# A change to a kernel

A Trainium2 kernel in raw Bass. Each change is traced through the code before it is run; then its result is given, and at the end why.

## The inputs

From the reference program:

~~~python
kernel_name = 'mk_audio_tower_d1_tok_audfeat512_r4_ba0586'
~~~

The reference program's inputs, by name, type and shape:

~~~text
x: float32 [16, 8008, 1]
L0_tok_W: float32 [128, 64]
L0_tok_pos_embed: float32 [1, 250, 128]
L0_attn_A: float32 [2, 128, 16]
L0_attn_D_skip: float32 [2, 128]
L0_attn_WB: float32 [2, 128, 16]
L0_attn_bB: float32 [2, 16]
L0_attn_WC: float32 [2, 128, 16]
L0_attn_bC: float32 [2, 16]
L0_attn_Wdt: float32 [2, 128, 128]
L0_attn_bdt: float32 [2, 128]
L0_attn_Wlin: float32 [2, 128, 128]
L0_attn_blin: float32 [2, 128]
L0_attn_Wdec: float32 [128, 128]
L0_attn_bdec: float32 [128]
L0_ffn_Wr: float32 [128, 8]
L0_ffn_br: float32 [8]
L0_ffn_W1: float32 [8, 128, 512]
L0_ffn_b1: float32 [8, 512]
L0_ffn_W2: float32 [8, 512, 128]
L0_ffn_b2: float32 [8, 128]
~~~

## The kernel

This version passes the check below. Parts that the changes do not touch are left out, as marked.

~~~python
import numpy as np
import concourse.bass as bass
from concourse import mybir
from contextlib import ExitStack
SEQS, LENGTH, CHANNELS, STATES, LAYERS = 16, 249, 128, 16, 2
PATCH, STRIDE = 64, 32
EXPERTS, HIDDEN, TOP = 8, 512, 2
PER_TILE = 2
# ... lines 9 to 14 stand in the diff
CHUNK = 125
CHUNK_AT = [0, 125, 249, 373]
FCH = HIDDEN // 128
EPS = 1e-5
def audio_tower(nc, x_rows, w_tok, pos, a_cols, w_dt, w_b, w_c, w_lin, w_dec, vecs, w_r, b_r, w_1, b_1, w_2, b_2,
                spread, gather, eye, earlier, out):
    f32, f32r = mybir.dt.float32, mybir.dt.float32r
    ALU, ACT, AX = mybir.AluOpType, mybir.ActivationFunctionType, mybir.AxisListType
    with ExitStack() as ctx:
        def sb(name, shape, dt=f32):
            return ctx.enter_context(nc.sbuf_tensor(name, shape, dt))
        def sem(name):
            return ctx.enter_context(nc.semaphore(name))
        rows = sb("rows", [PATCH, SEQS, LENGTH])
        wtok = sb("wtok", [PATCH, CHANNELS])
        pos2 = sb("pos2", [128, PER_TILE, LENGTH])
        acol = sb("acol", [128, LAYERS, GROUPS])
        wdt = sb("wdt", [128, LAYERS, 128])
        wb16 = sb("wb16", [128, LAYERS, STATES])
        wc16 = sb("wc16", [128, LAYERS, STATES])
        wb = sb("wb", [128, LAYERS, STATES, GCH])
        wc = sb("wc", [128, LAYERS, STATES, GCH])
        wlin = sb("wlin", [128, LAYERS, 128])
        wdec = sb("wdec", [128, 128])
        NV = 14
        vec = sb("vec", [128, NV])
        bdt, bbr, bcr, dsk, bln = (lambda l, k=k: vec[:, 2 * k + l:2 * k + l + 1] for k in range(5))
        bdec, epsc, zero, one = (vec[:, 10 + k:11 + k] for k in range(4))
        spread_in = sb("spread_in", [128, 8, 128])
        spreadr = sb("spreadr", [128, 8, 128], f32r)
        gath = sb("gath", [128, 4, 32])
        mean_w = sb("mean_w", [128, 128])
        ident = sb("ident", [128, 128])
        earl = sb("earl", [128, EXPERTS, EXPERTS])
        wr = sb("wr", [128, EXPERTS])
        brr = sb("brr", [128, EXPERTS])
        w1 = sb("w1", [128, EXPERTS, HIDDEN])
        b1 = sb("b1", [128, EXPERTS, FCH])
# ... lines 53 to 59 stand in the diff
        S_dx = [sb(f"S_dx{p}", [128, 2, TOK], f32r) for p in range(2)]
# ... lines 61 to 67 stand in the diff
        zexp = sb("zexp", [128, TOK])
        dt = sb("dt", [128, TOK])
        dx = sb("dx", [128, TOK])
        dt_hi, dt_lo, dx_hi, dx_lo = (sb(n, [128, TOK], f32r) for n in ("dt_hi", "dt_lo", "dx_hi", "dx_lo"))
        cen = sb("cen", [128, TOK])
        sq = sb("sq", [128, TOK])
        rstd = sb("rstd", [128, TOK])
        xn = sb("xn", [128, TOK])
        cen_h = sb("cen_h", [128, TOK])
        hid = [[sb(f"hid{k}{c}", [128, TOK]) for c in range(FCH)] for k in range(2)]
        prob = sb("prob", [CHUNK, 4, EXPERTS])
        lmax = sb("lmax", [CHUNK, 4])
        lsum = sb("lsum", [CHUNK, 4])
        lrec = sb("lrec", [CHUNK, 4])
        gt = sb("gt", [CHUNK, 4, EXPERTS, EXPERTS])
        eq = sb("eq", [CHUNK, 4, EXPERTS, EXPERTS])
        rank = sb("rank", [CHUNK, 4, EXPERTS])
        gate = sb("gate", [CHUNK, 4, EXPERTS])
        gateT = sb("gateT", [EXPERTS, 4, CHUNK])
        acc = sb("acc", [CHUNK, 4, 128])
        psum = ctx.enter_context(nc.psum_tensor("psum", [128, 8 * BANK], f32))
        def bank(k, n=TOK, p=128):
            return psum[0:p, k * BANK:k * BANK + n]
        DT, DX, NSUM, POST, PRE = 0, 2, 5, 6, 7
        param_in, tok_in, moe_in = sem("param_in"), sem("tok_in"), sem("moe_in")
        consts = sem("consts")
# ... lines 94 to 104 stand in the diff
        m_mean, m_cen, m_sq, m_var, m_ln, m_rstd, m_xn = (sem("m_" + n) for n in ("mean", "cen", "sq", "var", "ln", "rstd", "xn"))
        logit_done, shift_done, pexp_done, gate_step, gate_done = (sem(n) for n in ("logit_done", "shift_done", "pexp_done", "gate_step", "gate_done"))
        gateT_done, gateT_ready, init_done, init_ready = (sem(n) for n in ("gateT_done", "gateT_ready", "init_done", "init_ready"))
# ... lines 108 to 133 stand in the diff
                             (acol[:], a_cols), (pos2[:, 0, :], pos), (pos2[:, 1, :], pos), (spread_in[:], spread),
                             (gath[:], gather), (wlin[:], w_lin), (wdec[:], w_dec), (ident[:], eye), (earl[:], earlier),
                             (wr[:], w_r), (brr[:], b_r), (b2[:], b_2)):
                sp.dma_start(dst, src).then_inc(param_in, 16)
# ... lines 138 to 147 stand in the diff
                    sp.dma_start(S[par][64:128, 1, :].bitcast(f32), hi[64:128, :].bitcast(f32)).then_inc(s_in, 16)
                    sp.wait_ge(lo_done, lo_x)
# ... lines 150 to 158 stand in the diff
                sp.wait_ge(comb_done, tile_end)
                for k in range(4):
                    skip_rows = int(CHUNK_AT[k] < CHUNK * k)
                    n = CHUNK - skip_rows
                    sp.dma_start(out[bass.ds(row + CHUNK_AT[k] + skip_rows, n), :],
                                 acc[skip_rows:CHUNK, k, :]).then_inc(out_done, 16)
# ... lines 165 to 291 stand in the diff
                nc.scalar.activation(sq[:], cen[:], ACT.Square).then_inc(m_sq, 1)
                act.wait_ge(m_var, t + 1)
                nc.scalar.activation(rstd[:], bank(7), ACT.Ln, bias=epsc).then_inc(m_ln, 1)
                act.wait_ge(m_ln, t + 1)
                nc.scalar.activation(rstd[:], rstd[:], ACT.Exp, scale=-0.5).then_inc(m_rstd, 1)
                act.wait_ge(shift_done, t + 1)
                nc.scalar.activation(prob[:], prob[:], ACT.Exp).then_inc(pexp_done, 1)
                for e in range(EXPERTS):
                    for f in range(FCH):
                        act.wait_ge(up_done, t * 32 + 4 * e + f + 1)
                        if e >= 2:
                            act.wait_ge(down_done, t * EXPERTS + e - 1)
                        nc.scalar.activation(hid[e % 2][f][:], bank(f), ACT.Relu,
                                             bias=b1[:, e, f:f + 1]).then_inc(hid_done, 1)
                    if e == 0:
                        act.wait_ge(gateT_done, t + 1)
                        nc.scalar.copy(gateT[:].rearrange("e k p -> e (k p)"), bank(7, 4 * CHUNK, EXPERTS)).then_inc(gateT_ready, 1)
                        act.wait_ge(init_done, t + 1)
                        nc.scalar.copy(acc[:].rearrange("p k d -> p (k d)"), bank(6, 512, CHUNK)).then_inc(init_ready, 1)
                act.wait_ge(out_done, (t + 1) * 64)
        @block.vector
        def _(dve):
            nc.vector.memset(mean_w[:], 1.0 / CHANNELS).then_inc(consts, 1)
# ... lines 315 to 401 stand in the diff
                nc.vector.tensor_tensor(cen[:], tile_of(hT, t), bank(7), ALU.subtract).then_inc(m_cen, 1)
                nc.vector.tensor_copy(cen_h[:], tile_of(hT, t)).then_inc(m_h, 1)
                dve.wait_ge(m_rstd, t + 1)
                nc.vector.tensor_tensor(xn[:], cen[:], rstd[:], ALU.mult).then_inc(m_xn, 1)
                dve.wait_ge(logit_done, t + 1)
                lg = bank(7, 4 * EXPERTS, CHUNK).rearrange("p (k e) -> p k e", k=4)
                steps = [0]
                STEPS = 9
                def link(ins):
                    steps[0] += 1
                    ins.then_inc(gate_step, 1)
                    dve.wait_ge(gate_step, t * STEPS + steps[0])
                link(nc.vector.tensor_tensor(prob[:], lg, brr[0:CHUNK, :].unsqueeze(1).to_broadcast([CHUNK, 4, EXPERTS]), ALU.add))
                link(nc.vector.tensor_reduce(lmax[:], prob[:], AX.X, ALU.max))
                nc.vector.tensor_tensor(prob[:], prob[:], lmax[:].unsqueeze(2).to_broadcast([CHUNK, 4, EXPERTS]),
                                        ALU.subtract).then_inc(shift_done, 1)
                dve.wait_ge(pexp_done, t + 1)
                link(nc.vector.tensor_reduce(lsum[:], prob[:], AX.X, ALU.add))
                link(nc.vector.reciprocal(lrec[:], lsum[:]))
                link(nc.vector.tensor_tensor(prob[:], prob[:], lrec[:].unsqueeze(2).to_broadcast([CHUNK, 4, EXPERTS]), ALU.mult))
                other, own = prob[:].unsqueeze(2).to_broadcast(wide), prob[:].unsqueeze(3).to_broadcast(wide)
                nc.vector.tensor_tensor(gt[:], other, own, ALU.is_gt)
                link(nc.vector.tensor_tensor(eq[:], other, own, ALU.is_equal))
                for k in range(4):
                    ins = nc.vector.tensor_tensor(eq[:, k, :, :], eq[:, k, :, :], earl[0:CHUNK, :, :], ALU.mult)
                link(ins)
                link(nc.vector.tensor_tensor(gt[:], gt[:], eq[:], ALU.add))
                link(nc.vector.tensor_reduce(rank[:], gt[:], AX.X, ALU.add))
                nc.vector.scalar_tensor_tensor(out=gate[:], in0=rank[:], scalar=TOP - 0.5, in1=prob[:], op0=ALU.is_lt,
                                               op1=ALU.mult).then_inc(gate_done, 1)
                assert steps[0] == STEPS
                dve.wait_ge(init_ready, t + 1)
                dve.wait_ge(gate_done, t + 1)
                for e in range(EXPERTS):
                    dve.wait_ge(down_done, t * EXPERTS + e + 1)
                    if e:
                        dve.wait_ge(comb_done, t * EXPERTS + e)
                    for k in range(4):
                        ins = nc.vector.scalar_tensor_tensor(
                            out=acc[:, k, :], in0=psum[0:CHUNK, (4 + e % 2) * BANK + 128 * k:(4 + e % 2) * BANK + 128 * k + 128],
                            scalar=gate[:, k, e:e + 1], in1=acc[:, k, :], op0=ALU.mult, op1=ALU.add)
                    ins.then_inc(comb_done, 1)
# ... lines 444 to 543 stand in the diff
                def up(e):
                    for f in range(FCH):
                        if e:
                            pe.wait_ge(hid_done, t * 32 + 4 * e + f - 3)
                        nc.tensor.matmul(bank(f), w1[:, e, 128 * f:128 * f + 128], xn[:], start=True,
                                         stop=True).then_inc(up_done, 1)
                def down(e):
                    pe.wait_ge(hid_done, t * 32 + 4 * e + 4)
                    if e >= 2:
                        pe.wait_ge(comb_done, t * EXPERTS + e - 1)
                    for k in range(4):
                        for f in range(FCH):
                            ins = nc.tensor.matmul(
                                psum[0:CHUNK, (4 + e % 2) * BANK + 128 * k:(4 + e % 2) * BANK + 128 * k + 128],
                                hid[e % 2][f][:, CHUNK_AT[k]:CHUNK_AT[k] + CHUNK], w2[:, e, f, :],
                                start=(f == 0), stop=(f == FCH - 1))
                    ins.then_inc(down_done, 1)
                nc.tensor.matmul(bank(7), mean_w[:], tile_of(hT, t), start=True, stop=True).then_inc(m_mean, 1)
                pe.wait_ge(m_sq, t + 1)
                nc.tensor.matmul(bank(7), mean_w[:], sq[:], start=True, stop=True).then_inc(m_var, 1)
                pe.wait_ge(m_xn, t + 1)
                for k in range(4):
                    ins = nc.tensor.matmul(psum[0:CHUNK, 7 * BANK + 8 * k:7 * BANK + 8 * k + 8],
                                           xn[:, CHUNK_AT[k]:CHUNK_AT[k] + CHUNK], wr[:], start=True, stop=True)
                ins.then_inc(logit_done, 1)
                up(0)
                pe.wait_ge(gate_done, t + 1)
                for k in range(4):
                    ins = nc.tensor.transpose(psum[0:EXPERTS, 7 * BANK + CHUNK * k:7 * BANK + CHUNK * (k + 1)],
                                              gate[:, k, :], ident[0:CHUNK, 0:CHUNK])
                ins.then_inc(gateT_done, 1)
                pe.wait_ge(gateT_ready, t + 1)
                pe.wait_ge(m_h, t + 1)
                for k in range(4):
                    dst = psum[0:CHUNK, 6 * BANK + 128 * k:6 * BANK + 128 * k + 128]
                    nc.tensor.matmul(dst, cen_h[:, CHUNK_AT[k]:CHUNK_AT[k] + CHUNK], ident[:], start=True, stop=False)
                    ins = nc.tensor.matmul(dst, gateT[:, k, :], b2[:], start=False, stop=True)
                ins.then_inc(init_done, 1)
# ... lines 582 to 587 left out
def kernel(**inputs):
    import concourse.bacc as bacc
    from concourse.bass_utils import run_bass_kernel_spmd
    g = {k: np.asarray(v) for k, v in inputs.items()}
    c = np.ascontiguousarray
    at = lambda n: g["L0_attn_" + n]
    fn = lambda n: g["L0_ffn_" + n]
    samples = (LENGTH + 1) * STRIDE
    cols = [at("bdt").T, np.repeat(at("bB"), GCH, axis=1).T, np.repeat(at("bC"), GCH, axis=1).T, at("D_skip").T, at("blin").T,
            at("bdec")[:, None], np.full((128, 1), EPS, np.float32), np.zeros((128, 1), np.float32), np.ones((128, 1), np.float32)]
# ... lines 598 to 605 left out
    arrays = {
        "x_rows": g["x"][:, :samples, 0].reshape(SEQS, LENGTH + 1, STRIDE).transpose(2, 0, 1),
        "w_tok": g["L0_tok_W"].T,
        "pos": g["L0_tok_pos_embed"][0, :LENGTH].T,
        "a_cols": at("A").reshape(LAYERS, GROUPS, GCH, STATES).transpose(3, 2, 0, 1).reshape(128, LAYERS, GROUPS),
        "w_dt": at("Wdt").transpose(1, 0, 2), "w_b": at("WB").transpose(1, 0, 2), "w_c": at("WC").transpose(1, 0, 2),
        "w_lin": at("Wlin").transpose(1, 0, 2), "w_dec": at("Wdec"),
# ... lines 613 to 618 left out
    arrays = {k: c(v) for k, v in arrays.items()}
    nc = bacc.Bacc("TRN2", target_bir_lowering=False, num_devices=1)
    args = [nc.dram_tensor(k, v.shape, mybir.dt.from_np(v.dtype), kind="ExternalInput").ap() for k, v in arrays.items()]
    out = nc.dram_tensor("out", (TOKENS, CHANNELS), mybir.dt.float32, kind="ExternalOutput").ap()
    audio_tower(nc, *args, out)
    r = run_bass_kernel_spmd(nc, [arrays], core_ids=[0])
    return r.results[0]["out"].reshape(SEQS, LENGTH, CHANNELS)
~~~

## The check

Each version is built for the chip and then run in the instruction-level simulator with its race detector on. The run must end, and the outputs must be finite and agree with the reference within bounds. A version can fail by a data race, a semaphore race, a deadlock, NaN or inf, wrong values, a read of memory that it has not written, or a refusal by the build. The simulator fills memory that was never written with NaN and refuses most reads of bytes that still belong to an earlier tile.

## Change 1, to the kernel above

~~~diff
--- before.py
+++ after.py
@@ -9,6 +9,7 @@
 TOK = PER_TILE * LENGTH
 TILES = SEQS // PER_TILE
 TOKENS = SEQS * LENGTH
+SLOTS = TILES * LAYERS
 GROUPS = CHANNELS // (128 // STATES)
 GCH = CHANNELS // GROUPS
 BANK = 512
@@ -53,7 +54,7 @@
         w2 = sb("w2", [128, EXPERTS, FCH, 128])
         b2 = sb("b2", [EXPERTS, 128])
         hT = sb("hT", [128, TILES * TOK])
-        Y = [[sb(f"Y{p}{l}", [128, TOK]) for l in range(LAYERS)] for p in range(2)]
+        Y = [sb(f"Y{l}", [128, TOK]) for l in range(LAYERS)]
         B = [sb(f"B{p}", [128, TOK]) for p in range(2)]
         C = [sb(f"C{p}", [128, TOK]) for p in range(2)]
         S_dt = [sb(f"S_dt{p}", [128, 2, TOK], f32r) for p in range(2)]
@@ -61,7 +62,8 @@
         decay = [sb(f"decay{k}", [128, PER_TILE, LENGTH]) for k in range(4)]
         state = [sb(f"state{k}", [128, TOK]) for k in range(4)]
         hc = [sb(f"hc{k}", [128, TOK]) for k in range(8)]
-        skip = sb("skip", [128, TOK])
+        cen_w = sb("cen_w", [128, 128])
+        dskip = sb("dskip", [128, LAYERS, 128])
         act_y = sb("act_y", [128, TOK])
         lin1 = sb("lin1", [128, TOK])
         zpre = sb("zpre", [128, TOK])
@@ -94,11 +96,12 @@
         rep_dt, rep_dx = sem("rep_dt"), sem("rep_dx")
         exp_done, b_done, scan_done = sem("exp_done"), sem("b_done"), sem("scan_done")
         hc_done, nsum_done = sem("hc_done"), sem("nsum_done")
-        skip_done, relu_done, lin_done, linb_done = sem("skip_done"), sem("relu_done"), sem("lin_done"), sem("linb_done")
+        diag_done, abs_done, zexp_done, zlog_done = (sem(n) for n in ("diag_done", "abs_done", "zexp_done", "zlog_done"))
+        relu_done, lin_done, linb_done = sem("relu_done"), sem("lin_done"), sem("linb_done")
         dec_done, resid_done = sem("dec_done"), sem("resid_done")
-        tok_done, h_done, mean_done, cen_done = sem("tok_done"), sem("h_done"), sem("mean_done"), sem("cen_done")
+        tok_done, h_done, cenm_done, cen_done = sem("tok_done"), sem("h_done"), sem("cenm_done"), sem("cen_done")
         sq_done, var_done, ln_done, rstd_done, y0_done = (sem(n) for n in ("sq_done", "var_done", "ln_done", "rstd_done", "y0_done"))
-        wdt_done, z_done, soft_done, dt_done, dx_done = (sem(n) for n in ("wdt_done", "z_done", "soft_done", "dt_done", "dx_done"))
+        wdt_done, z_done, dt_done, dx_done = (sem(n) for n in ("wdt_done", "z_done", "dt_done", "dx_done"))
         hi_done, dtlo_done, dxlo_done, s_in = sem("hi_done"), sem("dtlo_done"), sem("dxlo_done"), sem("s_in")
         wb_done, b_ready, wc_done, c_ready = (sem(n) for n in ("wb_done", "b_ready", "wc_done", "c_ready"))
         m_h = sem("m_h")
@@ -108,26 +111,34 @@
         up_done, hid_done, down_done, comb_done, out_done = (sem(n) for n in ("up_done", "hid_done", "down_done", "comb_done", "out_done"))
         block = ctx.enter_context(nc.Block())
         def run_slots(engine, slot):
-            slot(0, 0)
-            with engine.Fori(0, TILES // 2 - 1) as q:
-                for c in (1, 2, 3):
-                    slot(q, c)
-                slot(q + 1, 0)
-            for c in (1, 2, 3):
-                slot(TILES // 2 - 1, c)
-        def starts(q):
-            return isinstance(q, int) and q == 0
+            slot(0, layer=0, after=None, project=(1, 0, 2), late=True, embed=1)
+            slot(1, layer=0, after=(0, 0), project=(2, 1, 1), late=True, embed=2)
+            slot(2, layer=1, after=(1, 0), project=(3, 0, 3), late=False, embed=None)
+            with engine.Fori(2, TILES - 1) as t:
+                slot(2 * t - 1, layer=0, after=(t - 2, 1), project=(2 * t, 1, 2 * t - 2), late=False, embed=t + 1)
+                slot(2 * t, layer=1, after=(t, 0), project=(2 * t + 1, 0, t + 2), late=False, embed=None)
+            h = 2 * TILES - 3
+            slot(h, layer=0, after=(TILES - 3, 1), project=(h + 1, 1, h - 1), late=False, embed=None)
+            slot(h + 1, layer=1, after=(TILES - 1, 0), project=(h + 2, 1, h + 1), late=True, embed=None)
+            slot(h + 2, layer=1, after=(TILES - 2, 1), project=None, late=False, embed=None)
+        def parity_of(h, layer):
+            return h % 2 if isinstance(h, int) else 1 - layer
         def group(i):
             return (i % 4) * 4 + i // 4
-        def posted_tile(q, c):
-            return 2 * q - 1 if c == 0 else 2 * q
-        def prepared_tile(q, c):
-            return 2 * q + 1 if c == 0 else 2 * q + 2
-        def last(q, c):
-            return isinstance(q, int) and q == TILES // 2 - 1 and c == 3
         def tile_of(tensor, t):
             return tensor[:, bass.ds(t * TOK, TOK)]
+        def early(x, n):
+            return isinstance(x, int) and x < n
+        def place(late):
+            p = 9 if late else 0
+            e = 0 if late else 5
+            at = dict(wdt=p, z=p + 1, wb=p + 1, abs=p + 2, b=p + 2, wc=p + 2, exp=p + 3, ln=p + 4, c=p + 4, dt=p + 5,
+                      dx=p + 6, dt_hi=p + 6, dt_lo=p + 7, dx_hi=p + 8, dx_lo=p + 9,
+                      sum3=2, relu=4, diag=6, lin=7, lin_b=8, dec=10, resid=12,
+                      tok=e, h=e + 1, cenm=e + 2, cen=e + 3, sq=e + 4, var=e + 5, lnv=e + 7, rstd=e + 8, normal=e + 9)
+            return {k: min(v, GROUPS - 1) for k, v in at.items()}
         PARAM_DMAS = 17
+        CONSTS = 2 + 4 + 1 + 2 * LAYERS + LAYERS
         @block.sync
         def _(sp):
             for dst, src in ((wtok[:], w_tok), (wdt[:], w_dt), (wb16[:], w_b), (wc16[:], w_c), (vec[:], vecs),
@@ -138,10 +149,9 @@
             sp.dma_start(w1[:], w_1).then_inc(moe_in, 16)
             sp.dma_start(w2[:], w_2).then_inc(moe_in, 16)
             sp.dma_start(b1[:], b_1).then_inc(moe_in, 16)
-            def value(x):
-                return x if isinstance(x, int) else sp.snap(x)
             def place_split(x, par):
-                first_hi, second_hi, lo_x = value(2 * x + 1), value(2 * x + 2), value(x + 1)
+                first_hi, second_hi, lo_x = ((2 * x + 1, 2 * x + 2, x + 1) if isinstance(x, int) else
+                                             (sp.snap(2 * x + 1), sp.snap(2 * x + 2), sp.snap(x + 1)))
                 for n, (S, hi, lo, lo_done) in enumerate(((S_dt, dt_hi, dt_lo, dtlo_done), (S_dx, dx_hi, dx_lo, dxlo_done))):
                     sp.wait_ge(hi_done, (first_hi, second_hi)[n])
                     sp.dma_start(S[par][0:64, 0, :].bitcast(f32), hi[0:64, :].bitcast(f32)).then_inc(s_in, 16)
@@ -150,9 +160,9 @@
                     sp.dma_start(S[par][64:128, 0, :].bitcast(f32), lo[0:64, :].bitcast(f32)).then_inc(s_in, 16)
                     sp.dma_start(S[par][0:64, 1, :].bitcast(f32), lo[64:128, :].bitcast(f32)).then_inc(s_in, 16)
             place_split(0, 0)
-            def slot(q, c):
-                if not last(q, c):
-                    place_split(4 * q + c + 1, (c + 1) % 2)
+            def slot(h, layer, after, project, late, embed):
+                if project:
+                    place_split(project[0], 1 - parity_of(h, layer))
             run_slots(sp, slot)
             with sp.Fori(0, TILES) as t:
                 tile_end, row = sp.snap((t + 1) * EXPERTS), sp.snap(t * TOK)
@@ -165,127 +175,157 @@
             sp.wait_ge(out_done, TILES * 4 * 16)
         @block.gpsimd
         def _(pool):
-            half = LENGTH + 1
             pool.dma_start(rows[0:STRIDE, :, :], x_rows[:, :, 0:LENGTH]).then_inc(tok_in, 16)
-            pool.dma_start(rows[STRIDE:PATCH, :, :], x_rows[:, :, 1:half]).then_inc(tok_in, 16)
-            def split(x, par, layer):
-                y = Y[par][layer]
-                pool.wait_ge(dt_done, x + 1)
-                if not (isinstance(x, int) and x == 0):
+            pool.dma_start(rows[STRIDE:PATCH, :, :], x_rows[:, :, 1:LENGTH + 1]).then_inc(tok_in, 16)
+            def low_dt(x):
+                pool.wait_ge(hi_done, 2 * x + 1)
+                if not early(x, 1):
                     pool.wait_ge(s_in, 128 * x)
-                    pool.wait_ge(dxlo_done, x)
-                nc.gpsimd.tensor_tensor(dx[:], dt[:], y[:], ALU.mult).then_inc(dx_done, 1)
-                pool.wait_ge(hi_done, 2 * x + 1)
                 nc.gpsimd.tensor_tensor(dt_lo[:], dt[:], dt_hi[:].bitcast(f32), ALU.subtract).then_inc(dtlo_done, 1)
-            split(0, 0, 0)
-            def slot(q, c):
-                s, par = 4 * q + c, c % 2
-                layer = c // 2
-                nxt = (c + 1) % 4
+            low_dt(0)
+            def slot(h, layer, after, project, late, embed):
+                at = place(late)
+                par = parity_of(h, layer)
+                pool.wait_ge(c_ready, h + 1)
                 for i in range(GROUPS):
-                    if i == 0:
-                        pool.wait_ge(c_ready, s + 1)
-                    pool.wait_ge(scan_done, 16 * s + i + 1)
-                    if not (starts(q) and c == 0 and i < 8):
-                        pool.wait_ge(nsum_done, 4 * s + i // 4 - 1)
+                    pool.wait_ge(scan_done, 16 * h + i + 1)
+                    if not (early(h, 1) and i < 8):
+                        pool.wait_ge(nsum_done, 4 * h + i // 4 - 1)
                     nc.gpsimd.tensor_tensor(hc[i % 8][:], state[i % 4][:], C[par][:], ALU.mult).then_inc(hc_done, 1)
-                    if i == 11 and not last(q, c):
-                        split(s + 1, nxt % 2, nxt // 2)
+                    if project and i == at["dt_lo"]:
+                        low_dt(project[0])
             run_slots(pool, slot)
         @block.scalar
         def _(act):
             nc.scalar.preload_act_table_set("natural_log_exp_and_others")
             act.wait_ge(param_in, 16 * PARAM_DMAS)
-            def softplus(x):
+            def z_rows(x, layer):
                 act.wait_ge(wdt_done, x + 1)
-                if not (isinstance(x, int) and x == 0):
+                if not early(x, 1):
                     act.wait_ge(dt_done, x)
-                l = None
-                nc.scalar.activation(zpre[:], bank(PRE), ACT.Identity, bias=bdt_col[0]).then_inc(z_done, 1)
+                nc.scalar.activation(zpre[:], bank(PRE), ACT.Identity, bias=bdt(layer)).then_inc(z_done, 1)
+            def z_abs(x):
                 act.wait_ge(z_done, x + 1)
-                nc.scalar.activation(zexp[:], zpre[:], ACT.Abs).then_inc(soft_done, 1)
-                act.wait_ge(soft_done, 3 * x + 1)
-                nc.scalar.activation(zexp[:], zexp[:], ACT.Exp, scale=-1.0).then_inc(soft_done, 1)
-                act.wait_ge(soft_done, 3 * x + 2)
-                nc.scalar.activation(zexp[:], zexp[:], ACT.Ln, bias=one).then_inc(soft_done, 1)
-            bdt_col = [None]
+                nc.scalar.activation(zexp[:], zpre[:], ACT.Abs).then_inc(abs_done, 1)
+            def z_exp(x):
+                act.wait_ge(abs_done, x + 1)
+                nc.scalar.activation(zexp[:], zexp[:], ACT.Exp, scale=-1.0).then_inc(zexp_done, 1)
+            def z_log(x):
+                act.wait_ge(zexp_done, x + 1)
+                nc.scalar.activation(zexp[:], zexp[:], ACT.Ln, bias=one).then_inc(zlog_done, 1)
             def b_rows(x, par, layer):
                 act.wait_ge(wb_done, x + 1)
-                if not (isinstance(x, int) and x < 2):
+                if not early(x, 2):
                     act.wait_ge(b_done, 16 * (x - 1))
                 nc.scalar.activation(B[par][:], bank(PRE), ACT.Identity, bias=bbr(layer)).then_inc(b_ready, 1)
             def c_rows(x, par, layer):
                 act.wait_ge(wc_done, x + 1)
-                if not (isinstance(x, int) and x < 2):
+                if not early(x, 2):
                     act.wait_ge(hc_done, 16 * (x - 1))
                 nc.scalar.activation(C[par][:], bank(PRE), ACT.Identity, bias=bcr(layer)).then_inc(c_ready, 1)
-            def high(x, n):
-                act.wait_ge((dt_done, dx_done)[n], x + 1)
-                if n == 0 and not (isinstance(x, int) and x == 0):
+            def high_dt(x):
+                act.wait_ge(dt_done, x + 1)
+                if not early(x, 1):
                     act.wait_ge(s_in, 128 * x)
-                if n == 0 and not (isinstance(x, int) and x < 2):
+                if not early(x, 2):
                     act.wait_ge(exp_done, 16 * (x - 1))
                     act.wait_ge(b_done, 16 * (x - 1))
-                nc.scalar.copy((dt_hi, dx_hi)[n][:], (dt, dx)[n][:]).then_inc(hi_done, 1)
-            def square(t):
+                nc.scalar.copy(dt_hi[:], dt[:]).then_inc(hi_done, 1)
+            def high_dx(x):
+                act.wait_ge(dx_done, x + 1)
+                nc.scalar.copy(dx_hi[:], dx[:]).then_inc(hi_done, 1)
+            def h_rows(t):
+                act.wait_ge(tok_done, t + 1)
+                nc.scalar.copy(tile_of(hT, t), bank(PRE)).then_inc(h_done, 1)
+            def centred(t):
+                act.wait_ge(cenm_done, t + 1)
+                if not early(t, 1):
+                    act.wait_ge(y0_done, t)
+                nc.scalar.copy(cen[:], bank(PRE)).then_inc(cen_done, 1)
+            def squared(t):
                 act.wait_ge(cen_done, t + 1)
                 nc.scalar.activation(sq[:], cen[:], ACT.Square).then_inc(sq_done, 1)
-            def inverse_std(t):
+            def log_variance(t):
                 act.wait_ge(var_done, t + 1)
                 nc.scalar.activation(rstd[:], bank(PRE), ACT.Ln, bias=epsc).then_inc(ln_done, 1)
+            def inverse_std(t):
                 act.wait_ge(ln_done, t + 1)
                 nc.scalar.activation(rstd[:], rstd[:], ACT.Exp, scale=-0.5).then_inc(rstd_done, 1)
-            def relu(x):
-                act.wait_ge(skip_done, x + 1)
-                nc.scalar.activation(act_y[:], skip[:], ACT.Relu).then_inc(relu_done, 1)
-            def lin_bias(x, par, layer):
-                act.wait_ge(lin_done, x + 1)
-                out_ = Y[par][1] if layer == 0 else lin1
-                nc.scalar.activation(out_[:], bank(POST), ACT.Identity, bias=bln(layer)).then_inc(linb_done, 1)
-            square(0)
+            def relu(h):
+                act.wait_ge(nsum_done, 4 * h + 4)
+                nc.scalar.activation(act_y[:], bank(NSUM), ACT.Relu).then_inc(relu_done, 1)
+            def lin_bias(h, layer):
+                act.wait_ge(lin_done, h + 1)
+                nc.scalar.activation((Y[1], lin1)[layer][:], bank(POST), ACT.Identity, bias=bln(layer)).then_inc(linb_done, 1)
+            def residual(t):
+                act.wait_ge(dec_done, t + 1)
+                nc.scalar.activation(tile_of(hT, t), bank(POST), ACT.Identity, bias=bdec).then_inc(resid_done, 1)
+            def prepare(x, par, layer):
+                z_rows(x, layer)
+                b_rows(x, par, layer)
+                z_abs(x)
+                c_rows(x, par, layer)
+                z_exp(x)
+                z_log(x)
+                high_dt(x)
+                high_dx(x)
+            h_rows(0)
+            centred(0)
+            squared(0)
+            log_variance(0)
             inverse_std(0)
-            bdt_col[0] = bdt(0)
-            softplus(0)
-            b_rows(0, 0, 0)
-            c_rows(0, 0, 0)
-            high(0, 0)
-            high(0, 1)
-            def slot(q, c):
-                s, par, layer = 4 * q + c, c % 2, c // 2
-                nxt, prv = (c + 1) % 4, (c + 3) % 4
-                middle = c in (1, 2)
+            prepare(0, 0, 0)
+            def slot(h, layer, after, project, late, embed):
+                at = place(late)
+                par = parity_of(h, layer)
                 for i in range(GROUPS):
-                    act.wait_ge(rep_dt, 16 * s + i + 1)
-                    if not (starts(q) and c == 0 and i < 4):
-                        act.wait_ge(scan_done, 16 * s + i - 3)
+                    act.wait_ge(rep_dt, 16 * h + i + 1)
+                    if not (early(h, 1) and i < 4):
+                        act.wait_ge(scan_done, 16 * h + i - 3)
                     nc.scalar.activation(decay[i % 4][:, :, 1:LENGTH],
                                          bank(DT + i % 2).rearrange("p (b t) -> p b t", b=PER_TILE)[:, :, 1:LENGTH],
                                          ACT.Exp, scale=acol[:, layer, group(i):group(i) + 1]).then_inc(exp_done, 1)
-                    if not (starts(q) and c == 0):
-                        if i == 4:
-                            relu(s - 1)
-                        if i == 6:
-                            lin_bias(s - 1, prv % 2, prv // 2)
-                    if last(q, c):
-                        continue
-                    if not middle and i == 3:
-                        square(prepared_tile(q, c))
-                    if not middle and i == 5:
-                        inverse_std(prepared_tile(q, c))
-                    if i == 8:
-                        bdt_col[0] = bdt(nxt // 2)
-                        softplus(s + 1)
-                    if i == 9:
-                        b_rows(s + 1, nxt % 2, nxt // 2)
-                    if i == 10:
-                        c_rows(s + 1, nxt % 2, nxt // 2)
-                    if i == 11:
-                        high(s + 1, 0)
-                    if i == 12:
-                        high(s + 1, 1)
+                    if after:
+                        t, l = after
+                        if i == at["relu"]:
+                            relu(h - 1)
+                        if i == at["lin_b"]:
+                            lin_bias(h - 1, l)
+                        if i == at["resid"] and l == 1:
+                            residual(t)
+                    if embed is not None:
+                        if i == at["h"]:
+                            h_rows(embed)
+                        if i == at["cen"]:
+                            centred(embed)
+                        if i == at["sq"]:
+                            squared(embed)
+                        if i == at["lnv"]:
+                            log_variance(embed)
+                        if i == at["rstd"]:
+                            inverse_std(embed)
+                    if project:
+                        x, l, _ = project
+                        if i == at["z"]:
+                            z_rows(x, l)
+                        if i == at["b"]:
+                            b_rows(x, 1 - par, l)
+                        if i == at["abs"]:
+                            z_abs(x)
+                        if i == at["exp"]:
+                            z_exp(x)
+                        if i == at["ln"]:
+                            z_log(x)
+                        if i == at["c"]:
+                            c_rows(x, 1 - par, l)
+                        if i == at["dt_hi"]:
+                            high_dt(x)
+                        if i == at["dx_hi"]:
+                            high_dx(x)
             run_slots(act, slot)
-            relu(15)
-            lin_bias(15, 1, 1)
+            relu(SLOTS - 1)
+            lin_bias(SLOTS - 1, 1)
+            residual(TILES - 1)
             act.wait_ge(moe_in, 48)
             with act.Fori(0, TILES) as t:
                 act.wait_ge(m_cen, t + 1)
@@ -315,87 +355,64 @@
             for k in range(4):
                 nc.vector.memset(decay[k][:, :, 0:1], 0.0).then_inc(consts, 1)
             dve.wait_ge(param_in, 16 * PARAM_DMAS)
+            nc.vector.tensor_scalar(cen_w[:], ident[:], 1.0 / CHANNELS, None, ALU.subtract).then_inc(consts, 1)
             nc.vector.tensor_copy(spreadr[:], spread_in[:]).then_inc(consts, 1)
             for l in range(LAYERS):
+                nc.vector.tensor_scalar(dskip[:, l, :], ident[:], dsk(l), None, ALU.mult).then_inc(consts, 1)
                 for wide, narrow in ((wb, wb16), (wc, wc16)):
                     nc.vector.tensor_copy(wide[:, l, :, :],
                                           narrow[:, l, :].unsqueeze(2).to_broadcast([128, STATES, GCH])).then_inc(consts, 1)
-            CONSTS = 1 + 4 + 1 + 2 * LAYERS
-            def embed(t):
-                dve.wait_ge(tok_done, t + 1)
-                nc.vector.tensor_tensor(tile_of(hT, t), bank(PRE), pos2[:].rearrange("p b t -> p (b t)"),
-                                        ALU.add).then_inc(h_done, 1)
-            def centre(t):
-                dve.wait_ge(mean_done, t + 1)
-                nc.vector.tensor_tensor(cen[:], tile_of(hT, t), bank(PRE), ALU.subtract).then_inc(cen_done, 1)
-            def normal(t, par):
+            def normal(t, h):
                 dve.wait_ge(rstd_done, t + 1)
-                nc.vector.tensor_tensor(Y[par][0][:], cen[:], rstd[:], ALU.mult).then_inc(y0_done, 1)
+                if h is not None:
+                    dve.wait_ge(diag_done, h + 1)
+                nc.vector.tensor_tensor(Y[0][:], cen[:], rstd[:], ALU.mult).then_inc(y0_done, 1)
             def step(x):
-                dve.wait_ge(soft_done, 3 * x + 3)
-                if not (isinstance(x, int) and x == 0):
+                dve.wait_ge(zlog_done, x + 1)
+                if not early(x, 1):
                     dve.wait_ge(dtlo_done, x)
                 nc.vector.scalar_tensor_tensor(out=dt[:], in0=zpre[:], scalar=0.0, in1=zexp[:], op0=ALU.max,
                                                op1=ALU.add).then_inc(dt_done, 1)
+            def step_times_y(x, layer):
+                dve.wait_ge(dt_done, x + 1)
+                nc.vector.tensor_tensor(dx[:], dt[:], Y[layer][:], ALU.mult).then_inc(dx_done, 1)
             def low_dx(x):
                 dve.wait_ge(hi_done, 2 * x + 2)
-                if not (isinstance(x, int) and x == 0):
+                if not early(x, 1):
                     dve.wait_ge(s_in, 128 * x)
                 nc.vector.tensor_tensor(dx_lo[:], dx[:], dx_hi[:].bitcast(f32), ALU.subtract).then_inc(dxlo_done, 1)
-            def add_skip(x, par, layer):
-                dve.wait_ge(nsum_done, 4 * x + 4)
-                if layer == 1:
-                    dve.wait_ge(linb_done, x - 1)
-                nc.vector.scalar_tensor_tensor(out=skip[:], in0=Y[par][layer][:], scalar=dsk(layer), in1=bank(NSUM),
-                                               op0=ALU.mult, op1=ALU.add).then_inc(skip_done, 1)
-            def residual(t):
-                dve.wait_ge(dec_done, t + 1)
-                nc.vector.scalar_tensor_tensor(out=tile_of(hT, t), in0=bank(POST), scalar=bdec, in1=tile_of(hT, t),
-                                               op0=ALU.add, op1=ALU.add).then_inc(resid_done, 1)
-            embed(0)
-            centre(0)
-            normal(0, 0)
+            normal(0, None)
             step(0)
+            step_times_y(0, 0)
             low_dx(0)
-            def slot(q, c):
-                s, par = 4 * q + c, c % 2
-                nxt, prv = (c + 1) % 4, (c + 3) % 4
-                middle = c in (1, 2)
+            def slot(h, layer, after, project, late, embed):
+                at = place(late)
+                par = parity_of(h, layer)
                 def drive(i):
-                    dve.wait_ge(rep_dx, 16 * s + i + 1)
+                    dve.wait_ge(rep_dx, 16 * h + i + 1)
                     nc.vector.tensor_tensor(bank(DX + i % 3), bank(DX + i % 3), B[par][:], ALU.mult).then_inc(b_done, 1)
-                dve.wait_ge(b_ready, s + 1)
+                dve.wait_ge(b_ready, h + 1)
                 drive(0)
                 for i in range(GROUPS):
                     if i + 1 < GROUPS:
                         drive(i + 1)
-                    dve.wait_ge(exp_done, 16 * s + i + 1)
-                    dve.wait_ge(b_done, 16 * s + i + 1)
-                    if not (starts(q) and c == 0 and i < 4):
-                        dve.wait_ge(hc_done, 16 * s + i - 3)
+                    dve.wait_ge(exp_done, 16 * h + i + 1)
+                    dve.wait_ge(b_done, 16 * h + i + 1)
+                    if not (early(h, 1) and i < 4):
+                        dve.wait_ge(hc_done, 16 * h + i - 3)
                     nc.vector.tensor_tensor_scan(state[i % 4][:], decay[i % 4][:].rearrange("p b t -> p (b t)"),
                                                  bank(DX + i % 3), 0.0, ALU.mult, ALU.add).then_inc(scan_done, 1)
-                    if not (starts(q) and c == 0):
-                        if i == 3:
-                            add_skip(s - 1, prv % 2, prv // 2)
-                        if i == 10 and not middle:
-                            residual(posted_tile(q, c))
-                    if last(q, c):
-                        continue
-                    if not middle:
-                        if i == 1:
-                            embed(prepared_tile(q, c))
-                        if i == 2:
-                            centre(prepared_tile(q, c))
-                        if i == 6:
-                            normal(prepared_tile(q, c), nxt % 2)
-                    if i == 10:
-                        step(s + 1)
-                    if i == 13:
-                        low_dx(s + 1)
+                    if embed is not None and i == at["normal"]:
+                        normal(embed, h)
+                    if project:
+                        x, l, _ = project
+                        if i == at["dt"]:
+                            step(x)
+                        if i == at["dx"]:
+                            step_times_y(x, l)
+                        if i == at["dx_lo"]:
+                            low_dx(x)
             run_slots(dve, slot)
-            add_skip(15, 1, 1)
-            residual(TILES - 1)
             wide = [CHUNK, 4, EXPERTS, EXPERTS]
             with dve.Fori(0, TILES) as t:
                 dve.wait_ge(m_mean, t + 1)
@@ -444,100 +461,109 @@
         @block.tensor
         def _(pe):
             pe.wait_ge(param_in, 16 * PARAM_DMAS)
-            pe.wait_ge(consts, 1 + 4 + 1 + 2 * LAYERS)
+            pe.wait_ge(consts, CONSTS)
             pe.wait_ge(tok_in, 32)
             def tokens(t, prepared):
                 if prepared is not None:
                     pe.wait_ge(c_ready, prepared)
                 nc.tensor.matmul(bank(PRE), wtok[:], rows[:].rearrange("p b t -> p (b t)")[:, bass.ds(t * TOK, TOK)],
-                                 start=True, stop=True).then_inc(tok_done, 1)
-            def mean(t):
+                                 start=True, stop=False)
+                nc.tensor.matmul(bank(PRE), ident[:], pos2[:].rearrange("p b t -> p (b t)"), start=False,
+                                 stop=True).then_inc(tok_done, 1)
+            def centre(t):
                 pe.wait_ge(h_done, t + 1)
-                nc.tensor.matmul(bank(PRE), mean_w[:], tile_of(hT, t), start=True, stop=True).then_inc(mean_done, 1)
+                nc.tensor.matmul(bank(PRE), cen_w[:], tile_of(hT, t), start=True, stop=True).then_inc(cenm_done, 1)
             def variance(t):
                 pe.wait_ge(sq_done, t + 1)
                 nc.tensor.matmul(bank(PRE), mean_w[:], sq[:], start=True, stop=True).then_inc(var_done, 1)
-            def project_dt(x, t, par, layer):
+            def project_dt(x, layer, ready, embed=None):
                 if layer == 0:
-                    pe.wait_ge(y0_done, t + 1)
+                    pe.wait_ge(y0_done, ready)
                 else:
-                    pe.wait_ge(linb_done, x - 1)
+                    pe.wait_ge(linb_done, ready)
+                if not early(x, 1):
                     pe.wait_ge(c_ready, x)
-                nc.tensor.matmul(bank(PRE), wdt[:, layer, :], Y[par][layer][:], start=True, stop=True).then_inc(wdt_done, 1)
-            def project_b(x, par, layer):
+                if embed is not None:
+                    pe.wait_ge(ln_done, embed + 1)
+                nc.tensor.matmul(bank(PRE), wdt[:, layer, :], Y[layer][:], start=True, stop=True).then_inc(wdt_done, 1)
+            def project_b(x, layer):
                 pe.wait_ge(z_done, x + 1)
-                nc.tensor.matmul(bank(PRE), wb[:, layer, :, :].rearrange("p n j -> p (n j)"), Y[par][layer][:],
+                nc.tensor.matmul(bank(PRE), wb[:, layer, :, :].rearrange("p n j -> p (n j)"), Y[layer][:],
                                  start=True, stop=True).then_inc(wb_done, 1)
-            def project_c(x, par, layer):
+            def project_c(x, layer):
                 pe.wait_ge(b_ready, x + 1)
-                nc.tensor.matmul(bank(PRE), wc[:, layer, :, :].rearrange("p n j -> p (n j)"), Y[par][layer][:],
+                nc.tensor.matmul(bank(PRE), wc[:, layer, :, :].rearrange("p n j -> p (n j)"), Y[layer][:],
                                  start=True, stop=True).then_inc(wc_done, 1)
-            def linear(x, layer):
-                pe.wait_ge(relu_done, x + 1)
+            def linear(h, layer):
+                pe.wait_ge(relu_done, h + 1)
                 nc.tensor.matmul(bank(POST), wlin[:, layer, :], act_y[:], start=True, stop=True).then_inc(lin_done, 1)
-            def decode(x):
-                pe.wait_ge(linb_done, x + 1)
-                nc.tensor.matmul(bank(POST), wdec[:], lin1[:], start=True, stop=True).then_inc(dec_done, 1)
-            def sum_states(s, k):
-                pe.wait_ge(hc_done, 16 * s + 4 * k + 4)
-                if k == 0 and not (isinstance(s, int) and s == 0):
-                    pe.wait_ge(skip_done, s)
+            def decode(h, t):
+                pe.wait_ge(linb_done, h + 1)
+                nc.tensor.matmul(bank(POST), wdec[:], lin1[:], start=True, stop=False)
+                nc.tensor.matmul(bank(POST), ident[:], tile_of(hT, t), start=False, stop=True).then_inc(dec_done, 1)
+            def skip_term(h, layer):
+                if not early(h, 1):
+                    pe.wait_ge(relu_done, h)
+                nc.tensor.matmul(bank(NSUM), dskip[:, layer, :], Y[layer][:], start=True, stop=False).then_inc(diag_done, 1)
+            def sum_states(h, k):
+                pe.wait_ge(hc_done, 16 * h + 4 * k + 4)
                 for i in range(4 * k, 4 * k + 4):
                     quad = group(i) // 4
                     ins = nc.tensor.matmul(psum[32 * quad:32 * quad + 32, NSUM * BANK:NSUM * BANK + TOK],
-                                           gath[:, group(i) % 4, :], hc[i % 8][:], start=(k == 0), stop=(k == 3))
+                                           gath[:, group(i) % 4, :], hc[i % 8][:], start=False, stop=(k == 3),
+                                           skip_group_check=True)
                 ins.then_inc(nsum_done, 1)
             tokens(0, None)
-            mean(0)
+            centre(0)
             variance(0)
-            project_dt(0, 0, 0, 0)
-            project_b(0, 0, 0)
-            project_c(0, 0, 0)
-            def slot(q, c):
-                s, par = 4 * q + c, c % 2
-                nxt, prv = (c + 1) % 4, (c + 3) % 4
-                middle = c in (1, 2)
-                first = starts(q) and c == 0
-                pe.wait_ge(s_in, 128 * (s + 1))
+            project_dt(0, 0, 1)
+            project_b(0, 0)
+            project_c(0, 0)
+            def slot(h, layer, after, project, late, embed):
+                at = place(late)
+                par = parity_of(h, layer)
+                pe.wait_ge(s_in, 128 * (h + 1))
                 for i in range(GROUPS):
                     g = group(i)
-                    if not (first and i < 2):
-                        pe.wait_ge(exp_done, 16 * s + i - 1)
+                    if not (early(h, 1) and i < 2):
+                        pe.wait_ge(exp_done, 16 * h + i - 1)
                     nc.tensor.matmul(bank(DT + i % 2), spreadr[:, g % 8, :], S_dt[par][:, g // 8, :], start=True,
                                      stop=True).then_inc(rep_dt, 1)
-                    if not (first and i < 3):
-                        pe.wait_ge(scan_done, 16 * s + (i - 2 if i >= 3 else (0, -2, -1)[i]))
+                    if not (early(h, 1) and i < 3):
+                        pe.wait_ge(scan_done, 16 * h + (i - 2 if i >= 3 else (0, -2, -1)[i]))
                     nc.tensor.matmul(bank(DX + i % 3), spreadr[:, g % 8, :], S_dx[par][:, g // 8, :], start=True,
                                      stop=True).then_inc(rep_dx, 1)
-                    if not first:
-                        if i == 3:
-                            sum_states(s - 1, 3)
-                        if i == 6:
-                            linear(s - 1, prv // 2)
-                        if i == 9 and not middle:
-                            decode(s - 1)
+                    if after and i == at["sum3"]:
+                        sum_states(h - 1, 3)
+                    if i == at["diag"]:
+                        skip_term(h, layer)
+                    if after:
+                        t, l = after
+                        if i == at["lin"]:
+                            linear(h - 1, l)
+                        if i == at["dec"] and l == 1:
+                            decode(h - 1, t)
                     if i in (7, 11, 15):
-                        sum_states(s, i // 4 - 1)
-                    if last(q, c):
-                        continue
-                    if not middle:
-                        t = prepared_tile(q, c)
-                        if i == 1:
-                            tokens(t, s + 1)
-                        if i == 2:
-                            mean(t)
-                        if i == 5:
-                            variance(t)
-                    if i == 8:
-                        project_dt(s + 1, prepared_tile(q, c), nxt % 2, nxt // 2)
-                    if i == 9:
-                        project_b(s + 1, nxt % 2, nxt // 2)
-                    if i == 10:
-                        project_c(s + 1, nxt % 2, nxt // 2)
+                        sum_states(h, i // 4 - 1)
+                    if embed is not None:
+                        if i == at["tok"]:
+                            tokens(embed, (h + 1 if late else h + 2))
+                        if i == at["cenm"]:
+                            centre(embed)
+                        if i == at["var"]:
+                            variance(embed)
+                    if project:
+                        x, l, ready = project
+                        if i == at["wdt"]:
+                            project_dt(x, l, ready, embed if late else None)
+                        if i == at["wb"]:
+                            project_b(x, l)
+                        if i == at["wc"]:
+                            project_c(x, l)
             run_slots(pe, slot)
-            sum_states(15, 3)
-            linear(15, 1)
-            decode(15)
+            sum_states(SLOTS - 1, 3)
+            linear(SLOTS - 1, 1)
+            decode(SLOTS - 1, TILES - 1)
             pe.wait_ge(resid_done, TILES)
             pe.wait_ge(moe_in, 48)
             with pe.Fori(0, TILES) as t:
~~~

### Trace

1. The hunks, in order.
 - Constants: SLOTS = 8·2 = 16.
 - Buffers: Y shrinks from four to two tiles (Y[0], Y[1]); skip goes; cen_w and dskip come in.
 - Semaphores: skip_done, soft_done and mean_done go; diag_done, abs_done, zexp_done, zlog_done and cenm_done come in.
 - run_slots: a new slot order; place(late) gives the iteration of each job.
 - sync: place_split is driven by project. gpsimd: the dx product leaves, low_dt stays.
 - scalar: softplus is cut up; ACT takes h_rows, centred and residual.
 - vector: cen_w and dskip are built; embed, centre, add_skip and residual go; step_times_y comes in.
 - tensor: identity matmuls add pos and hT; cen_w centres; skip_term opens the NSUM bank; project_dt gets a ready count.

2. CONSTS = 2 + 4 + 1 + 2·2 + 2 = 13. The vector block increments once for mean_w, four times for decay, once for cen_w, once for spreadr, and per layer one dskip and two wide copies: 1+4+1+1+2·3 = 13. Equal. cen_w is ident − 1/128, the centring matrix, and it is read only after `pe.wait_ge(consts, CONSTS)`.

3. Space: three old [128,498] fp32 tiles go (two Y, skip), 5976 bytes per partition, against cen_w 512 and dskip 1024. The total shrinks.

4. Opening sequence. tokens(0) opens the group in PRE with start=True and the ident matmul adds pos2. h_rows(0) waits tok_done 1; centre(0) waits h_done 1 before overwriting PRE; centred(0) waits cenm_done 1; variance(0) waits sq_done 1, which follows cen_done. log_variance, inverse_std and normal(0, None) give y0_done = 1. project_dt(0, 0, 1) waits for exactly that, and ln_done precedes it, so PRE is free. project_b waits z_done 1 and project_c waits b_ready 1. The chain is ordered.

5. The split for slot 0. step(0) waits zlog_done 1; step_times_y waits dt_done 1; high_dt and high_dx wait dt_done and dx_done; low_dt waits hi_done 1; low_dx waits hi_done 2. The sync queue then issues eight DMAs of 16, so s_in = 128 and `pe.wait_ge(s_in, 128 * (h + 1))` passes for h = 0.

6. NSUM: does start=False add correctly? skip_term writes all 128 partitions and 498 columns with start=True at i = 6, before sum_states(h, 0) at i = 7. Per the Trainium skill's PSUM page, a later matmul without first_mm adds where the has_written bit is set, and the opening matmul covers the whole footprint, each quadrant included. From slot 1 on, relu_done h guards the reopening. This closes on `pe.wait_ge(relu_done, h)`.

7. Parity and order. Slots are 0: tile 0 layer 0; 1: tile 1 layer 0; 2: tile 0 layer 1; then t = 2..6 gives 2t−1 (tile t, layer 0) and 2t (tile t−1, layer 1); 13 is tile 7 layer 0; 14 and 15 are layer 1 of tiles 6 and 7. `1 - layer` gives parity 1 for 2t−1 and 0 for 2t, matching h % 2.

8. Y[0] has a single copy. normal(embed, h) overwrites it while slot h may still need it. The PE readers for slot h are the three projections issued in slot h−1 and skip_term(h); `dve.wait_ge(diag_done, h + 1)` follows the last, and the skill's TensorE page says matmuls complete in program order. The DVE reader step_times_y(h) is covered by low_dx(h), earlier on the DVE queue: it waits hi_done 2·h+2, which high_dx gives only after its wait for dx_done h+1. No overwrite ahead of a reader.

9. Slot 0 has late=True, so p = 9 and e = 0. That gives tok 0, h 1, cenm 2, cen 3, sq 4, var 5, lnv 7, rstd 8, normal 9, and wdt 9. Walk it. PE i = 0: tokens(1, 1), c_ready 1 is reached. ACT i = 1: h_rows(1). PE i = 2: centre(1) waits h_done 2, for which ACT needs only rep_dt 2, issued at PE i = 1. ACT i = 4: squared(1), needing rep_dt 5 from PE i = 4; PE i = 5: variance(1). ACT i = 8: inverse_std(1), needing rep_dt 9 from PE i = 8. All reachable.

10. PE i = 9, slot 0: rep_dt and rep_dx for i = 9 are issued, bringing rep_dx to at most 10. Then `if i == at["wdt"]` calls project_dt(1, 0, 2, 1), with `pe.wait_ge(y0_done, ready)`, ready = 2. The opening normal gave 1. Who gives the second increment? normal(1, 0) on the vector queue, at i = 9.

11. Does DVE reach that line? At i = 9 its body begins with `if i + 1 < GROUPS: drive(i + 1)`, that is drive(10), with `dve.wait_ge(rep_dx, 16 * h + i + 1)` inside, i being 10: rep_dx ≥ 11. Only after it come scan 9 and `normal(embed, h)`. The eleventh rep_dx increment comes from PE iteration i = 10, which stands behind the y0_done ≥ 2 wait of iteration 9 in the PE stream. PE needs normal(1); normal(1) stands behind drive(10); drive(10) needs PE i = 10. A cycle.

12. Could another source break it? y0_done is incremented only in normal, rep_dx only by the PE loop, and both streams wait in program order. `min(v, GROUPS - 1)` leaves 9 at 9. The old code had normal at i = 6 and project_dt at i = 8, so drive(7) needed only PE i = 7. The new pair needs normal at 8 or earlier for wdt = 9.

13. The other slots, briefly. Slot 1 is late too, but projects layer 1: PE i = 9 waits linb_done 1 and ln_done 3; lin_bias is at ACT i = 8 and log_variance at ACT i = 7, both needing rep_dt no higher than 9. That runs. With late False, normal at 14 serves a projection in the next slot: slot 3 gives y0_done 4, slot 4 waits t + 2 = 4. Slot 14 waits linb_done 14, supplied at ACT i = 8. The cycle is in slot 0 alone.

14. Anything earlier? Before PE i = 9 the handoffs of PRE, cen, sq, rstd and the split are each closed by the waits in steps 4, 5 and 9, with centred(1) also behind y0_done 1. No race or unwritten read appears there. The two-matmul groups in PRE are plain fp32 ones into one bank.

15. Weighing: the cycle of step 11 holds on every schedule, in the first slot, before any output. The forecast is a hang with PE on y0_done ≥ 2 and DVE on rep_dx ≥ 11, the other engines starving behind them.

Verdict before the run: it deadlocks (chance of passing: 3 in 100).

### Result

The version deadlocked.

~~~text
DeadlockException: Deadlock detected!
simulate(): machine quiescent with 6 timeline(s) still parked — deadlock:
  Core 0: PE waits for DVE, DVE waits for PE.
  The program has branches, so an instruction said to be still to come may never run.
  Core 0: PE is stuck at I-2880 (EventSemaphore, just before kernel.py:488): y0_done (Sem128) is 1 and must be >= 2. DVE I-1794 (TensorTensor, kernel.py:369) would add 1, but comes 4 instructions after I-1787, where DVE is stuck; 2 more instructions would add to it.
  Core 0: DVE is stuck at I-1787 (TensorTensor, kernel.py:393): rep_dx (Sem105) is 10 and must be >= 11. PE I-2885 (Matmult, kernel.py:534) would add 1, but comes 3 instructions after I-2880, where PE is stuck; 117 more instructions would add to it.
  Core 0: SP is stuck at I-85 (DMACopy, kernel.py:157): hi_done (Sem133) is 2 and must be >= 3. ACT I-854 (TensorCopy, kernel.py:233) would add 1, but comes 20 instructions after I-822, where ACT is stuck; 13 more instructions would add to it.
  Core 0: ACT is stuck at I-822 (EventSemaphore, just before kernel.py:285): rep_dt (Sem104) is 10 and must be >= 11. PE I-2883 (Matmult, kernel.py:530) would add 1, but comes 2 instructions after I-2880, where PE is stuck; 117 more instructions would add to it.
  Core 0: PL is stuck at I-261 (EventSemaphore, just before kernel.py:194): scan_done (Sem108) is 9 and must be >= 10. DVE I-1791 (TensorScalarPtr, kernel.py:403) would add 1, but comes 2 instructions after I-1787, where DVE is stuck; 118 more instructions would add to it.
~~~

## Trying a fix

Step 11 found it: PE parks on y0_done at 1, needing 2, while DVE parks on rep_dx at 10, needing 11, before normal(1, 0). The change's `normal=e + 9` is one iteration late; `normal=e + 8` needs only drive(9), whose rep_dx increment PE issues before project_dt.

~~~diff
--- before.py
+++ after.py
@@ -136,5 +136,5 @@
                       dx=p + 6, dt_hi=p + 6, dt_lo=p + 7, dx_hi=p + 8, dx_lo=p + 9,
                       sum3=2, relu=4, diag=6, lin=7, lin_b=8, dec=10, resid=12,
-                      tok=e, h=e + 1, cenm=e + 2, cen=e + 3, sq=e + 4, var=e + 5, lnv=e + 7, rstd=e + 8, normal=e + 9)
+                      tok=e, h=e + 1, cenm=e + 2, cen=e + 3, sq=e + 4, var=e + 5, lnv=e + 7, rstd=e + 8, normal=e + 8)
             return {k: min(v, GROUPS - 1) for k, v in at.items()}
         PARAM_DMAS = 17
~~~

At i = 8 DVE has passed drive(9), for which ten rep_dx increments suffice. inverse_std(1) needs rep_dt 9, and diag_done 1 comes at PE i = 6, so y0_done reaches 2. With late False normal moves to 13, beside rstd; its waits stay. No count or space changes. The remaining risk is a second fault behind slot 0, in the clamped jobs at i = 15 or the single Y[1], whose waits appear closed. Chance of passing: 88 in 100.

The patched version stopped with an error in the simulator.

~~~text
RuntimeError: Attempt to read from psum tensor psum but that data is in the middle of an accumulation group. 
~~~

### A second try, on top of the first

The first fault is gone: the message is no longer a deadlock, and one that it hid now shows. The message names tensor psum only, with no bank, line or engine, so the place is likely. The parked run had already read the two-matmul group in PRE, but not NSUM. relu(0), at i = 4 of slot 1, is the first reader of NSUM. skip_term, which the change brought in, opens one group over 128 partitions with start=True, stop=False. sum_states ends it in four writes of 32 partitions, marked skip_group_check=True; these likely leave the opened group unclosed. The old sum_states opened and closed each quadrant with one footprint and no such mark. This repair opens the four groups that sum_states closes, and lets the check see both ends; merely moving the read would close nothing.

~~~diff
--- before.py
+++ after.py
@@ -505,5 +505,8 @@
                 if not early(h, 1):
                     pe.wait_ge(relu_done, h)
-                nc.tensor.matmul(bank(NSUM), dskip[:, layer, :], Y[layer][:], start=True, stop=False).then_inc(diag_done, 1)
+                for quad in range(4):
+                    ins = nc.tensor.matmul(psum[32 * quad:32 * quad + 32, NSUM * BANK:NSUM * BANK + TOK],
+                                           dskip[:, layer, 32 * quad:32 * quad + 32], Y[layer][:], start=True, stop=False)
+                ins.then_inc(diag_done, 1)
             def sum_states(h, k):
                 pe.wait_ge(hc_done, 16 * h + 4 * k + 4)
@@ -511,6 +514,5 @@
                     quad = group(i) // 4
                     ins = nc.tensor.matmul(psum[32 * quad:32 * quad + 32, NSUM * BANK:NSUM * BANK + TOK],
-                                           gath[:, group(i) % 4, :], hc[i % 8][:], start=False, stop=(k == 3),
-                                           skip_group_check=True)
+                                           gath[:, group(i) % 4, :], hc[i % 8][:], start=False, stop=(k == 3))
                 ins.then_inc(nsum_done, 1)
             tokens(0, None)
~~~

Each quadrant now gets one opening matmul, four additions and one closing, all on the same 32 partitions and 498 columns. The column slices of dskip give the same rows as before, and each start clears only its own quadrant. diag_done still rises once per slot, after the last of the four, so every count holds. The risk left is that the unnamed read lies elsewhere, or that a later slot or the values hide a further fault. Chance of passing: 85 in 100.

The patched version passed the check.

The last run passes, so the deadlock and the open-group refusal are both gone; the patched version was not run on a chip. The first try cures the deadlock by order. The second meets the simulator's group check; by the `has_written` rule it leaves the sums on a chip as they were. "four additions and one closing" is false: each quadrant gets one opening matmul and four additions, the fourth being the closing one. The split and the dropped `skip_group_check=True` were tested only together. The price is four `skip_term` matmuls for one, and `normal` one iteration earlier.

## Why change 1 failed

Each stream waits in program order, and neither semaphore of the cycle has another source that can run first; both rules come from the code. The earlier kernel had `normal` at i = 6, behind `drive(7)`, and `project_dt` at i = 8. A chip would hang too: the circular waits are in the instruction streams. That was not run on a chip.

The deadlock hid a second fault. The simulator refuses a read of PSUM whose accumulation group is still open. The runs bear out that NSUM was the place: the group was opened over 128 partitions, ended quadrant by quadrant under `skip_group_check=True`, and read by `relu`. With opening and closing matmuls on the same 32 partitions, and the check back on, the read is accepted. The runs do not tell which of the two, footprint or mark, kept it open. The earlier kernel had no such mix: `sum_states` both opened and closed each quadrant. This rule is the simulator's. By the Trainium skill's PSUM page the `has_written` bits decide whether a matmul adds, and step 6 argues that the sums were right by them.

The trace in hindsight. The forecast was right, and by the real cause. Step 11 decided it, with step 12 excluding other sources. Step 12's remark that `wdt` 9 needs `normal` at 8 or earlier was borne out: the first try moved `normal` alone to 8, and its run met no deadlock.

One side number is false. Step 13 says of slot 1 "both needing rep_dt no higher than 9", but the wait is `16 * h + i + 1`, so `lin_bias` at i = 8 stands behind 25 and `log_variance` at i = 7 behind 24; the conclusion there is unaffected, since PE issues those before its wait at i = 9.

Step 13's "The cycle is in slot 0 alone" rests on the waits in the code: the patched version ran the later slots, but with `normal` one iteration earlier there too, so its pass does not test the original placement. Step 6 asked whether NSUM adds correctly, not whether the simulator would see its group closed before `relu` reads it, and so it missed the second fault. No step rested on left-out lines.

To carry over. When jobs are rescheduled by iteration index across in-order engine streams, compare each wait with everything ahead of its producer in that stream, including look-ahead work such as `drive(i + 1)`, which needs the other engine to be one iteration further on. When a new matmul opens an accumulation group, ask also whether the simulator will see the group closed before its first reader. Opening it on the footprint of the matmuls that close it, with the group check on, passed here; the runs do not show that both are needed.
